# Low parts of the second channel half's outer weights: computed by ScalarE and an accumulating DMA instead of VectorE

A Trainium2 kernel in raw Bass, reviewed for correctness before it was run.

## The reference

~~~python
import numpy as np
import jax
import jax.numpy as jnp
def _softmax(x, axis=-1):
    return jax.nn.softmax(x, axis=axis)
def _gelu(x):
    return jax.nn.gelu(x, approximate=True)
def _silu(x):
    return jax.nn.silu(x)
def _sigmoid(x):
    return jax.nn.sigmoid(x)
def _layernorm(x, axis=-1, eps=1e-5):
    m = jnp.mean(x, axis=axis, keepdims=True)
    v = jnp.var(x, axis=axis, keepdims=True)
    return (x - m) / jnp.sqrt(v + eps)
def _scatter_add(tgt, idx, src, axis=0):
    return tgt.at[idx].add(src)
def _segment_sum(src, seg, n):
    return jax.ops.segment_sum(src, seg, n)
kernel_name = 'mk_conv_seq_d1_conv_nchw256_3f3193'
def setup_inputs(seed: int = 0):
    np.random.seed(seed)
    _w = jnp.asarray
    def _rec_inputs():
        import jax
        import jax.numpy as jnp
        _gk = jax.random.key(seed)
        x = -0.0002023 + 1 * jax.random.normal(jax.random.fold_in(_gk, 1), (32, 256, 28, 28), jnp.float32)
        return x
    x = _rec_inputs()
    def _L0_conv_setup():
        import jax, jax.numpy as jnp
        import numpy as np
        KH = KW = 9
        PAD = KH // 2
        NUM_LEVELS = 2
        ANG_LEVELS = 6
        FACBASE = 2
        NBINS = NUM_LEVELS * ANG_LEVELS
        BH, BW = (4, 3)
        EPS = 1e-05
        DN = ('NCHW', 'OIHW', 'NCHW')
        def _logpolar_masks():
            masks = np.zeros((NBINS, 1, KH, KW), np.float32)
            cy, cx = (KH // 2, KW // 2)
            two_pi = 2.0 * np.pi
            for i in range(KH):
                for j in range(KW):
                    dy, dx = (i - cy, j - cx)
                    r = np.hypot(dy, dx)
                    if r < 1.0:
                        continue
                    lev = int(np.floor(np.log(r) / np.log(FACBASE)))
                    lev = min(max(lev, 0), NUM_LEVELS - 1)
                    th = np.arctan2(dy, dx) % two_pi
                    ang = min(int(th / (two_pi / ANG_LEVELS)), ANG_LEVELS - 1)
                    masks[lev * ANG_LEVELS + ang, 0, i, j] = 1.0
            cnt = masks.sum(axis=(1, 2, 3), keepdims=True)
            return masks / np.maximum(cnt, 1.0)
        _MASKS = _logpolar_masks()
        def log_pooling(x):
            B, C, H, W = x.shape
            k = jnp.asarray(_MASKS, dtype=x.dtype)
            y = jax.lax.conv_general_dilated(x.reshape(B * C, 1, H, W), k, (1, 1), [(PAD, PAD), (PAD, PAD)], dimension_numbers=DN)
            y = y.reshape(B, C, BH, BW, H, W)
            y = y.transpose(0, 1, 4, 2, 5, 3)
            return y.reshape(B, C, BH * H, BW * W)
        key = jax.random.key(seed)
        ks = jax.random.split(key, 4)
        B, C, H, W = (32, 256, 28, 28)
        return {'x': jax.random.normal(ks[0], (B, C, H, W), jnp.float32), 'w_conv1': jax.random.normal(ks[1], (C, C, BH, BW), jnp.float32) * 0.02, 'w_center': jax.random.normal(ks[2], (C, C, 1, 1), jnp.float32) * 0.05, 'b_center': jax.random.normal(ks[3], (C,), jnp.float32) * 0.01, 'gamma': jnp.ones((C,), jnp.float32), 'beta': jnp.zeros((C,), jnp.float32)}
    _L0_conv_all = _L0_conv_setup()
    _L0_conv_in = {k: v for k, v in _L0_conv_all.items() if k in ('w_conv1', 'w_center', 'b_center', 'gamma', 'beta', )}
    del _L0_conv_all
    return {
        "x": x,
        "L0_conv_w_conv1": _L0_conv_in["w_conv1"],
        "L0_conv_w_center": _L0_conv_in["w_center"],
        "L0_conv_b_center": _L0_conv_in["b_center"],
        "L0_conv_gamma": _L0_conv_in["gamma"],
        "L0_conv_beta": _L0_conv_in["beta"],
    }
def reference(x, L0_conv_w_conv1, L0_conv_w_center, L0_conv_b_center, L0_conv_gamma, L0_conv_beta):
    import jax
    import jax.numpy as jnp
    def _L0_conv_ref(x, w_conv1, w_center, b_center, gamma, beta):
        import jax, jax.numpy as jnp
        import numpy as np
        KH = KW = 9
        PAD = KH // 2
        NUM_LEVELS = 2
        ANG_LEVELS = 6
        FACBASE = 2
        NBINS = NUM_LEVELS * ANG_LEVELS
        BH, BW = (4, 3)
        EPS = 1e-05
        DN = ('NCHW', 'OIHW', 'NCHW')
        def _logpolar_masks():
            masks = np.zeros((NBINS, 1, KH, KW), np.float32)
            cy, cx = (KH // 2, KW // 2)
            two_pi = 2.0 * np.pi
            for i in range(KH):
                for j in range(KW):
                    dy, dx = (i - cy, j - cx)
                    r = np.hypot(dy, dx)
                    if r < 1.0:
                        continue
                    lev = int(np.floor(np.log(r) / np.log(FACBASE)))
                    lev = min(max(lev, 0), NUM_LEVELS - 1)
                    th = np.arctan2(dy, dx) % two_pi
                    ang = min(int(th / (two_pi / ANG_LEVELS)), ANG_LEVELS - 1)
                    masks[lev * ANG_LEVELS + ang, 0, i, j] = 1.0
            cnt = masks.sum(axis=(1, 2, 3), keepdims=True)
            return masks / np.maximum(cnt, 1.0)
        _MASKS = _logpolar_masks()
        def log_pooling(x):
            B, C, H, W = x.shape
            k = jnp.asarray(_MASKS, dtype=x.dtype)
            y = jax.lax.conv_general_dilated(x.reshape(B * C, 1, H, W), k, (1, 1), [(PAD, PAD), (PAD, PAD)], dimension_numbers=DN)
            y = y.reshape(B, C, BH, BW, H, W)
            y = y.transpose(0, 1, 4, 2, 5, 3)
            return y.reshape(B, C, BH * H, BW * W)
        xp = log_pooling(x)
        out = jax.lax.conv_general_dilated(xp, w_conv1, (BH, BW), 'VALID', dimension_numbers=DN)
        out = out + jax.lax.conv_general_dilated(x, w_center, (1, 1), 'VALID', dimension_numbers=DN)
        out = out + b_center[None, :, None, None]
        mean = out.mean(axis=(0, 2, 3), keepdims=True)
        var = out.var(axis=(0, 2, 3), keepdims=True)
        out = (out - mean) * jax.lax.rsqrt(var + EPS)
        out = out * gamma[None, :, None, None] + beta[None, :, None, None]
        return jax.nn.relu(out + x)
    def _gn(v, G=32, eps=1e-5):
        B_, C_, H_, W_ = v.shape
        g = v.reshape(B_, G, C_ // G, H_, W_)
        m = jnp.mean(g, axis=(2, 3, 4), keepdims=True)
        s = jnp.var(g, axis=(2, 3, 4), keepdims=True)
        return ((g - m) / jnp.sqrt(s + eps)).reshape(v.shape)
    def _ln_c(v, eps=1e-6):
        m = jnp.mean(v, axis=1, keepdims=True)
        s = jnp.var(v, axis=1, keepdims=True)
        return (v - m) / jnp.sqrt(s + eps)
    def _ln_t(v, eps=1e-5):
        m = jnp.mean(v, axis=-1, keepdims=True)
        s = jnp.var(v, axis=-1, keepdims=True)
        return (v - m) / jnp.sqrt(s + eps)
    def _to_tokens(v):
        B_, C_, H_, W_ = v.shape
        return v.reshape(B_, C_, H_ * W_).transpose(0, 2, 1)
    def _from_tokens(t, like):
        B_, C_, H_, W_ = like.shape
        return t.transpose(0, 2, 1).reshape(B_, C_, H_, W_)
    x = _L0_conv_ref(x, L0_conv_w_conv1, L0_conv_w_center, L0_conv_b_center, L0_conv_gamma, L0_conv_beta)
    return x
_drawn_inputs = setup_inputs
def setup_inputs(seed=0):
    import zlib
    import numpy as np
    out = dict(_drawn_inputs(seed))
    spreads = {'L0_conv_gamma': (1.0, 0.2), 'L0_conv_beta': (0.0, 0.1)}
    factors = {}
    for name, (base, spread) in spreads.items():
        noise = np.random.default_rng([zlib.crc32(name.encode()), seed]).standard_normal(out[name].shape)
        drawn = base * np.exp(spread * noise) if base else spread * noise
        out[name] = jnp.asarray(drawn.astype(out[name].dtype))
    for name, factor in factors.items():
        out[name] = (out[name] * factor).astype(out[name].dtype)
    return out
~~~

## The kernel before

This version passed the check below.

Parts that the change does not touch are left out, as marked.

~~~python
from contextlib import ExitStack
import concourse.bass as bass
import numpy as np
from concourse import mybir
def conv_bn_relu_program(nc, x, x_wide, w_raw, w_side, b_center, gamma, beta, out, y_dram):
    F32 = mybir.dt.float32
    F32R = mybir.dt.float32r
    ALU = mybir.AluOpType
    ACT = mybir.ActivationFunctionType
    AXIS_X = mybir.AxisListType.X
    IMAGES, P, CH, W, H = x.shape
    EDGE, RIM = 2, 4
    TALL_PITCH = H + 2 * RIM
    CHANNELS = P * CH
    HW = H * W
    U = W // 2
    HALF = U * H
    EPS = 1e-5
    SHORTER = HALF - U
    TALL = H + 2
    RAW_A, RAW_C, RAW_D, RAW_F, RAW_MID, RAW_OUTER = 0, 1, 2, 3, 4, 7
    RAW = 13
    TAP_M1, TAP_M2, TAP_C, TAP_D, TAP_F, TAP_A, TAP_OUTER = 0, 3, 6, 7, 8, 9, 10
    TAPS = 16
    INNER_TAPS = TAP_OUTER
    GROUPS = [(TAP_M1, TAP_C, None, 0.25), (TAP_C, TAP_D, RAW_C, 1.0), (TAP_D, TAP_F, RAW_D, 0.5),
# ... lines 27 to 29 left out
    M_GROUP, INNER_GROUPS, FIRST_OUTER_GROUP = 1, 5, 6
    PAIRS = 3
    PAIR_PLACES = [[(1, 0), (0, 0)], [(1, 0), (0, 0)], [(0, 2), (0, 0)]]
    PAIR_SHAPE = [(U - 1, H), (U - 1, H), (U, H - 2)]
    HALF_PLANE = (U - 1) * H
    assert HALF_PLANE == U * (H - 2)
    PAIR = 4 * HALF_PLANE
    ROW3_H, ROW3V_H = H + 4, H + 5
    EDGES = 4
    ROW3_AT, ROW3V_AT = 3, 2
    ROW2_H = ENDS_H = TALL_PITCH
    X_PAD = (W + 2) * H
    BANK = 512
    MBANK = 2 * CH
    ctx = ExitStack()
    with ctx:
        def sb(name, size, dt=F32):
            return ctx.enter_context(nc.sbuf_tensor(name, [P, size], dt))
        def sem(name):
            return ctx.enter_context(nc.semaphore(name))
        def view(buf, first, *dims):
            whole = buf[:, :]
            return bass.AP(whole.tensor, whole.offset + first, [list(whole.ap[0]), *map(list, dims)])
        start_of, end_of, used = {}, {}, [0]
        with ExitStack() as phase1:
            def reused(name, size, dt=F32):
# ... lines 56 to 59 left out
                return phase1.enter_context(nc.sbuf_tensor(name, [P, size], dt))
            w_stage = reused("w_stage", CH * RAW * CHANNELS)
            spare = reused("spare", 10 * CH * HW - CH * RAW * CHANNELS)
            w_first = reused("w_first", 2 * INNER_TAPS * CHANNELS, F32R)
            w_first_outer = reused("w_first_outer", 2 * (TAPS - INNER_TAPS) * CHANNELS, F32R)
            d03 = reused("d03", ROW3_H * (W + 3) + EDGES)
            row2 = reused("row2", (W + 3) * ROW2_H)
            ends = reused("ends", W * ENDS_H)
            INNER = 6 * HALF
            inner_split = reused("inner_split", 2 * INNER, F32R)
            w_inner = reused("w_inner", 2 * INNER_TAPS * CHANNELS, F32R)
            pooled_split = reused("pooled_split", PAIRS * 2 * PAIR, F32R)
            w_outer = reused("w_outer", 2 * (TAPS - INNER_TAPS) * CHANNELS, F32R)
        PLACE = CH * HW
        PART = 16 * PLACE
        assert PART <= start_of["inner_split"]
        phase2 = sb("phase2", PART)
        phase2_rest = sb("phase2_rest", used[0] - PART)
        def reused_view(first, *dims):
            if first < PART:
                return view(phase2, first, *dims)
# ... lines 81 to 85 left out
        INNER_LOW = start_of["inner_split"] + INNER
        POOLED_LOW = start_of["pooled_split"] + PAIR
        def row3(first, *dims):
            return view(d03, ROW3_AT + first, *dims)
        def row3v(first, *dims):
            return reused_view(start_of["pooled_split"] + ROW3V_AT + first, *dims)
        def d_edges():
            return view(d03, 0, (TALL, 2 * U), (TALL - 1, 2))
        def row3v_edges():
            return row3v(-ROW3V_AT, (ROW3V_H, W + 3), (1, EDGES))
        def w_part(c, lo, tap):
            if tap < INNER_TAPS:
                return (w_first, w_inner)[c], (lo * INNER_TAPS + tap) * CHANNELS
            return (w_first_outer, w_outer)[c], (lo * (TAPS - INNER_TAPS) + tap - INNER_TAPS) * CHANNELS
        def w_sums(c, first, n):
            return view((y_stage, spare)[c], first * CHANNELS, (1, n * CHANNELS))
        LAST = IMAGES - 1
        PLACES = used[0] // PLACE
        SLOTS = 1 + PLACES // 2
        assert IMAGES % SLOTS == 0
        ROUNDS = IMAGES // SLOTS
        def places_within(name):
            return end_of[name] // PLACE
        AFTER_STAGE = places_within("spare")
        AFTER_FIRST_INNER = places_within("w_first")
        AFTER_FIRST = places_within("w_first_outer")
        AFTER_SUMS = places_within("ends")
        AFTER_INNER = places_within("w_inner")
        AFTER_PAIR = (start_of["pooled_split"] + 2 * 2 * PAIR) // PLACE
        ALL_PLACES = 2 * (SLOTS - 1)
        def tail_image(round_, d):
            turn = SLOTS * round_ + d
            return {0: LAST, 1: LAST - 1, LAST: 0}.get(turn, turn - 1)
        def y_place(image, first, *dims):
            if isinstance(image, int) and image == LAST - 1:
                return view(phase2, first, *dims)
            return view(y_stage, first, *dims)
        def y_slot(d):
            return y_stage[:, :] if d == 0 else reused_view(2 * (d - 1) * PLACE, (1, PLACE))
        def x_slot(d, o):
            if d == 0:
                return view(x_pad, o * X_PAD + 2 * H, (1, HW))
            return reused_view((2 * d - 1) * PLACE + o * HW, (1, HW))
        def x_slot_whole(d):
            if d == 0:
                return view(x_pad, 2 * H, (X_PAD, CH), (1, HW))
            return reused_view((2 * d - 1) * PLACE, (HW, CH), (1, HW))
        minus_pivot = sb("minus_pivot", CH)
        sums = sb("sums", 2 * CH * IMAGES)
# ... lines 135 to 139 left out
        bet = sb("bet", CH)
        var = sb("var", CH)
        std = sb("std", CH)
        rstd = sb("rstd", CH)
        newton = sb("newton", CH)
        bn_scale = sb("bn_scale", CH)
        bn_shift = sb("bn_shift", CH)
        acc = ctx.enter_context(nc.psum_tensor("acc", [P, 8 * BANK], F32))
        params_loaded = sem("params_loaded")
        w_loaded = [[sem(f"w_loaded{c}{part}") for part in range(2)] for c in range(CH)]
        w_plus_ready = sem("w_plus_ready")
        w_sums_ready = sem("w_sums_ready")
        w_moved = sem("w_moved")
        w_hi_ready = sem("w_hi_ready")
        w_lo_ready = sem("w_lo_ready")
        zeroed = sem("zeroed")
        warmed_up = sem("warmed_up")
        x_loaded = [sem(f"x_loaded{c}") for c in range(CH)]
        d_ready = sem("d_ready")
        v_ready = sem("v_ready")
        inner_hi_ready = sem("inner_hi_ready")
        inner_lo_ready = sem("inner_lo_ready")
        row2_begun = sem("row2_begun")
        row2_ready = sem("row2_ready")
        ends_begun = sem("ends_begun")
        sum_turns = sem("sum_turns")
        row3_ready = sem("row3_ready")
        row3v_ready = sem("row3v_ready")
        box4_ready = sem("box4_ready")
        box3_ready = sem("box3_ready")
        ends_ready = sem("ends_ready")
# ... lines 171 to 192 left out
        WARM_UP = 70
        KINDS = 2
        MOMENTS = KINDS * CH
        FREE = 1
        def wait_from_one(engine, semaphore, count):
            if isinstance(count, int) and count <= 0:
                return
            engine.wait_ge(semaphore, count)
        block = ctx.enter_context(nc.Block())
        ZEROED = 9
        @block.gpsimd
        def _(pool):
# ... lines 205 to 212 left out
            def add_from(image, c, buf, first_column, n_columns):
                return pool.dma_start(view(buf, 0, (1, n_columns * TALL_PITCH)),
                                      x_wide[bass.ds(image, 1), :, c, bass.ds(
                                          (first_column + EDGE) * TALL_PITCH, n_columns * TALL_PITCH)]
                                      .rearrange("n p f -> p (n f)"), accum_op=ALU.add)
            def wait_first(semaphore, count):
                pool.wait_ge(semaphore, count)
                nc.gpsimd.sem_inc(sum_turns, 1)
            def image_sums(image):
                for c in range(CH):
                    s = CH * image + c
                    wait_first(row2_begun, s + 1)
                    add_from(image, c, row2, -1, W + 3).then_inc(row2_ready, 16)
                    wait_first(ends_begun, s + 1)
                    add_from(image, c, ends, 2, W).then_inc(ends_ready, 16)
                    if isinstance(image, int) and c == 0:
                        sum_weights()
            def sum_weights():
                parts = [w_side[:, k, :] for k in range(3)]
                parts += 2 * [w_raw[:, 1, RAW_MID:RAW_MID + 3, :].rearrange("p k o -> p (k o)")]
                pool.dma_start(w_sums(1, 0, 3), parts[0]).then_inc(w_plus_ready, 16)
                for k in range(1, len(parts)):
                    wait_first(w_plus_ready, 16 * k)
                    pool.dma_start(w_sums(1, 0, 3), parts[k], accum_op=ALU.add).then_inc(w_plus_ready, 16)
            image_sums(0)
            with pool.Fori(1, IMAGES) as image:
                image_sums(image)
            for round_ in range(1, ROUNDS):
                for d in range(SLOTS):
                    pool.wait_ge(stored[d], 16 * round_)
                    pool.dma_start(x_slot_whole(d), x[tail_image(round_, d)].rearrange("p c w h -> p c (w h)"))\
                        .then_inc(tail_x_loaded[d], 16)
        @block.sync
        def _(sp):
            def load_x(image, c):
                sp.dma_start(view(x_pad, c * X_PAD + 2 * H, (1, HW)),
                             x[bass.ds(image, 1), :, c].rearrange("n p w h -> p (n w h)"))\
                    .then_inc(x_loaded[c], 16)
            def load_weights(c, part):
                first, end = ((0, RAW_OUTER), (RAW_OUTER, RAW))[part]
                sp.dma_start(view(w_stage, (c * RAW + first) * CHANNELS, (1, (end - first) * CHANNELS)),
                             w_raw[:, c, first:end, :].rearrange("p k o -> p (k o)"))\
                    .then_inc(w_loaded[c][part], 16)
            def image_steps(image, first=False, last=False):
                for c in range(CH):
                    if not last:
                        sp.wait_ge(row3_ready, CH * image + c + 1)
                        sp.wait_ge(v_ready, CH * image + c + 1)
                        sp.wait_ge(ends_begun, CH * image + c + 1)
                        load_x(image + 1, c)
                    if c == 0 and not first and not last:
                        sp.wait_ge(y_ready, CH * image + FREE)
                        sp.dma_start(y_dram[bass.ds(image - 1, 1)].rearrange("n p f -> p (n f)"),
                                     y_stage[:, :]).then_inc(y_saved, 16)
            def load_tail_y(round_, d):
                sp.dma_start(y_slot(d), y_dram[tail_image(round_, d)]).then_inc(tail_loaded[d], 16)
            def load_tail_x(round_, d):
                sp.dma_start(x_slot_whole(d), x[tail_image(round_, d)].rearrange("p c w h -> p c (w h)"))\
                    .then_inc(tail_loaded[d], 16)
            def load_places(first, end):
                for k in range(max(first, 1), min(end, ALL_PLACES)):
                    (load_tail_x if k % 2 else load_tail_y)(0, 1 + k // 2)
            load_x(0, 0)
            load_weights(0, 0)
            sp.wait_ge(row2_ready, 16)
            load_weights(0, 1)
            load_x(0, 1)
            load_weights(1, 0)
            load_weights(1, 1)
            for dst, src in ((bias, b_center), (gam, gamma), (bet, beta)):
                sp.dma_start(dst[:, :], src).then_inc(params_loaded, 16)
            image_steps(0, first=True)
            with sp.Fori(1, LAST - 2) as image:
                image_steps(image)
            image_steps(LAST - 2)
            sp.wait_ge(w_lo_ready, CH * len(GROUPS))
            sp.wait_ge(y_saved, 16 * (LAST - 3))
            load_places(1, 2)
            image_steps(LAST - 1)
            load_places(2, 9)
            image_steps(LAST, last=True)
            sp.wait_ge(y_saved, 16 * (LAST - 1))
            load_places(9, AFTER_STAGE)
            sp.wait_ge(inner_done, CH * IMAGES - 1)
            load_places(AFTER_STAGE, AFTER_FIRST_INNER)
            sp.wait_ge(pooled_done, PAIRS * (CH * IMAGES - 1))
            load_places(AFTER_FIRST_INNER, AFTER_FIRST)
            sp.wait_ge(inner_lo_ready, 2 * CH * IMAGES)
            sp.wait_ge(pooled_ready, PAIRS * CH * IMAGES)
            load_places(AFTER_FIRST, AFTER_SUMS)
            sp.wait_ge(inner_done, CH * IMAGES)
            load_places(AFTER_SUMS, AFTER_INNER)
            sp.wait_ge(pooled_done, PAIRS * CH * IMAGES - 1)
            load_places(AFTER_INNER, AFTER_PAIR)
            sp.wait_ge(pooled_done, PAIRS * CH * IMAGES)
            load_places(AFTER_PAIR, ALL_PLACES)
            for round_ in range(1, ROUNDS):
                for d in range(SLOTS):
                    sp.wait_ge(stored[d], 16 * round_)
                    load_tail_y(round_, d)
            for d in range(SLOTS):
                sp.wait_ge(stored[d], 16 * ROUNDS)
        @block.scalar
        def _(act):
            def split_weights(c, groups):
                for g in groups:
                    a, b, raw, factor = GROUPS[g]
                    if raw is None:
                        act.wait_ge(w_sums_ready, c + 1)
                        source = w_sums(c, 0, b - a)
                    else:
                        act.wait_ge(w_loaded[c][raw >= RAW_OUTER], 16)
                        source = view(w_stage, (c * RAW + raw) * CHANNELS, (1, (b - a) * CHANNELS))
                    dst, at = w_part(c, 0, a)
                    nc.scalar.activation(view(dst, at, (1, (b - a) * CHANNELS)), source, ACT.Copy,
                                         scale=factor).then_inc(w_hi_ready, 1)
            def split_inner(s):
                act.wait_ge(v_ready, s + 1)
                nc.scalar.activation(view(inner_split, 0, (1, SD)), reused_view(INNER_LOW, (1, SD)), ACT.Copy)\
                    .then_inc(inner_hi_ready, 1)
                nc.scalar.activation(view(inner_split, SD, (HALF, 2), (H, U), (1, H)),
                                     view(d03, 2, (U * TALL - 2, 2), (TALL, U), (1, H)), ACT.Copy)\
                    .then_inc(inner_hi_ready, 1)
            def begin_sum(image, c, buf, n_columns, begun):
                act.wait_ge(x_loaded[c], 16 * (image + 1))
                nc.scalar.activation(view(buf, RIM, (TALL_PITCH, n_columns), (1, H)),
                                     view(x_pad, c * X_PAD, (H, n_columns), (1, H)), ACT.Copy).then_inc(begun, 1)
            def begin_row2(image, c):
                begin_sum(image, c, row2, W + 3, row2_begun)
            def begin_ends(image, c):
                begin_sum(image, c, ends, W, ends_begun)
            def split_pooled(s, j):
                act.wait_ge(pooled_ready, PAIRS * s + j + 1)
                nc.scalar.activation(view(pooled_split, 2 * j * PAIR, (1, PAIR)),
                                     reused_view(POOLED_LOW + 2 * j * PAIR, (1, PAIR)), ACT.Copy)\
                    .then_inc(pooled_hi_ready, 1)
            def copy_middle(image):
                act.wait_ge(m_done, image + 1)
                wait_from_one(act, y_measured, MOMENTS * image)
                if isinstance(image, int) and image == LAST:
                    act.wait_ge(y_saved, 16 * (LAST - 1))
                else:
                    wait_from_one(act, y_saved, 16 * image)
                if isinstance(image, int) and image == 0:
                    act.wait_ge(w_lo_ready, CH * len(GROUPS))
                for m in range(2):
                    nc.scalar.activation(y_place(image, m * H, (HW, CH), (2 * H, U), (1, H)),
                                         view(acc, (MBANK + CH * m) * BANK, (BANK, CH), (1, U), (U, H)), ACT.Copy)\
                        .then_inc(m_copied, 1)
            def make_pivot():
                for o in range(CH):
                    act.wait_ge(y_ready, o + 1 + FREE)
                    wait_from_one(act, pivot_ready, o)
                    nc.scalar.activation(unread[:, :], view(y_stage, o * HW, (1, HW)), ACT.Identity,
                                         scale=-1.0 / HW, accum_out=minus_pivot[:, o:o + 1])\
                        .then_inc(pivot_ready, 1)
            def measure(image, o):
                act.wait_ge(y_ready, CH * image + o + 1 + FREE)
                act.wait_ge(pivot_ready, CH)
                for kind, function in enumerate((ACT.Identity, ACT.Square)):
                    wait_from_one(act, y_measured, MOMENTS * image + KINDS * o + kind)
                    nc.scalar.activation(unread[:, :], y_place(image, o * HW, (1, HW)), function,
                                         bias=minus_pivot[:, o:o + 1],
                                         accum_out=sums[:, bass.ds((kind * CH + o) * IMAGES + image, 1)])\
                        .then_inc(y_measured, 1)
            def image_steps(image, first=False, second=False, last=False):
                for c in range(CH):
                    s = CH * image + c
                    if c == 0 and not first:
                        copy_middle(image - 1)
                    split_inner(s)
                    if c == 1 and not first:
                        measure(image - 1, 1)
                    if first:
                        split_weights(c, range(len(GROUPS)))
                        act.wait_ge(warmed_up, 1)
                    following = (image, 1) if c == 0 else (image + 1, 0)
                    ended = last and c == CH - 1
                    split_pooled(s, 0)
                    act.wait_ge(pooled_ready, PAIRS * s + 2)
                    if not ended:
                        begin_row2(*following)
                    split_pooled(s, 1)
                    split_pooled(s, 2)
                    if not ended:
                        begin_ends(*following)
                    if second and c == 0:
                        make_pivot()
                    if c == 0 and not first:
                        measure(image - 1, 0)
            act.sem_inc(m_copied, FREE)
            act.wait_ge(zeroed, 1)
            nc.scalar.activation(std[:, :], std[:, :], ACT.Sqrt)
            act.wait_ge(zeroed, ZEROED)
            begin_row2(0, 0)
            begin_ends(0, 0)
            image_steps(0, first=True)
            image_steps(1, second=True)
            with act.Fori(2, LAST) as image:
                image_steps(image)
            image_steps(LAST, last=True)
            copy_middle(LAST)
            for o in range(CH):
                measure(LAST, o)
            act.wait_ge(var_ready, 1)
            nc.scalar.activation(std[:, :], var[:, :], ACT.Sqrt).then_inc(std_ready, 1)
            act.wait_ge(bn_ready, 1)
            for round_ in range(ROUNDS):
                for d in range(SLOTS):
                    turn = round_ * SLOTS + d
                    for o in range(CH):
                        act.wait_ge(scaled, CH * turn + o + 1)
                        nc.scalar.activation(x_slot(d, o), x_slot(d, o), ACT.Relu,
                                             bias=bn_shift[:, o:o + 1]).then_inc(relu_done, 1)
                    act.wait_ge(relu_done, CH * (turn + 1))
                    act.dma_start(out[tail_image(round_, d)].rearrange("p c w h -> p c (w h)"),
                                  x_slot_whole(d)).then_inc(stored[d], 16)
        @block.vector
        def _(dve):
            add = lambda out_, a, b: nc.vector.tensor_tensor(out_, a, b, ALU.add)
            sub = lambda out_, a, b: nc.vector.tensor_tensor(out_, a, b, ALU.subtract)
            chain = [0]
# ... lines 435 to 438 left out
            def transform_weights(c):
                def raw(k, n=1):
                    return view(w_stage, (c * RAW + k) * CHANNELS, (1, n * CHANNELS))
                def side(k, n=1):
                    return view(y_stage, (3 + k) * CHANNELS, (1, n * CHANNELS))
                dve.wait_ge(w_loaded[c][0], 16)
                if c == 1:
                    dve.wait_ge(w_plus_ready, 5 * 16)
# ... lines 447 to 453 left out
                nc.vector.scalar_tensor_tensor(out=side(2), in0=raw(RAW_C), scalar=2.0, in1=raw(RAW_A),
                                               op0=ALU.mult, op1=ALU.add).then_inc(w_moved, 1)
                dve.wait_ge(w_moved, 1)
                nc.vector.scalar_tensor_tensor(out=view(y_stage, 0, (1, 3 * CHANNELS)), in0=raw(RAW_MID, 3),
# ... lines 458 to 460 left out
                nc.vector.scalar_tensor_tensor(out=side(0, 3), in0=raw(RAW_MID, 3), scalar=-2.0,
                                               in1=side(0, 3), op0=ALU.mult, op1=ALU.add)\
                    .then_inc(w_sums_ready, 1)
            def lo_of_weights(c, groups):
                for g in groups:
                    a, b, raw, factor = GROUPS[g]
                    dve.wait_ge(w_hi_ready, c * len(GROUPS) + g + 1)
                    if raw is None:
                        source = w_sums(c, 0, b - a)
# ... lines 470 to 473 left out
                    nc.vector.scalar_tensor_tensor(
                        out=view(lo, lo_at, (1, (b - a) * CHANNELS)), in0=source, scalar=factor,
                        in1=view(hi, hi_at, (1, (b - a) * CHANNELS)).bitcast(F32),
                        op0=ALU.mult, op1=ALU.subtract).then_inc(w_lo_ready, 1)
            every_other_column = (2 * H, U), (1, H)
            def take_middle(image):
                dve.wait_ge(m_copied, 2 * image + 2 + FREE)
                even, odd = (y_place(image, q * H, (HW, CH), *every_other_column) for q in range(2))
                add(even, even, odd).then_inc(middle_summed, 1)
                dve.wait_ge(middle_summed, image + 1)
                nc.vector.scalar_tensor_tensor(out=odd, in0=odd, scalar=-2.0, in1=even,
                                               op0=ALU.mult, op1=ALU.add).then_inc(middle_taken, 1)
            def take_y(image):
                dve.wait_ge(pooled_done, PAIRS * CH * (image + 1))
                dve.wait_ge(middle_taken, image + 1 + FREE)
                for o in range(CH):
                    y = y_place(image, o * HW, (H, 2), (2 * H, U), (1, H))
                    add(y, view(acc, 2 * o * BANK, (BANK, 2), (H, U), (1, H)), y).then_inc(y_ready, 1)
            def pooled_place(s, j, first, *dims):
                wait_from_one(dve, pooled_done, PAIRS * s - PAIRS + j + 1)
# ... lines 494 to 512 left out
            def differences(image, c):
# ... lines 514 to 524 left out
                dve.wait_ge(d_ready, s + 1)
                add(reused_view(INNER_LOW + VD, (HALF, 2), (H, U), (1, H)),
                    view(d03, 0, (U * TALL + 1, 2), (TALL, U), (1, H)),
                    view(d03, 1, (U * TALL + 1, 2), (TALL, U), (1, H))).then_inc(v_ready, 1)
            def lo_of_sums(s):
                dve.wait_ge(inner_hi_ready, 2 * s + 1)
                sub(view(inner_split, INNER, (1, SD)), reused_view(INNER_LOW, (1, SD)),
                    view(inner_split, 0, (1, SD)).bitcast(F32)).then_inc(inner_lo_ready, 1)
            def lo_of_shifted(s):
# ... lines 534 to 537 left out
            def three_columns(image, c):
# ... lines 539 to 541 left out
                wait_from_one(dve, pooled_done, PAIRS * s - PAIRS + 1)
                if not (isinstance(image, int) and s == 0):
                    nc.vector.memset(row3v_edges(), 0.0)
                dve.wait_ge(inner_lo_ready, 2 * s + 2)
                nc.vector.memset(row3(-ROW3_AT, (ROW3_H, W + 3), (1, EDGES)), 0.0)
                add(row3(1, (ROW3_H, W + 2), (1, H)), view(row2, 4, (ROW2_H, W + 2), (1, H)),
                    columns(c, 0, 1, W + 2)).then_inc(row3_ready, 1)
                dve.wait_ge(row3_ready, s + 1)
                add(row3v(2, (ROW3V_H, W + 2), (1, H + 1)), row3(0, (ROW3_H, W + 2), (1, H + 1)),
                    row3(1, (ROW3_H, W + 2), (1, H + 1))).then_inc(row3v_ready, 1)
            def boxes(s):
                dve.wait_ge(row3v_ready, s + 1)
                three = row3(1, (ROW3_H, W + 2), (1, H + 2))
                add(three, row3v(1, (ROW3V_H, W + 2), (1, H + 2)), three).then_inc(box3_ready, 1)
                dve.wait_ge(box3_ready, s + 1)
                four = row3v(0, (ROW3V_H, W + 2), (1, H + 3))
                add(four, four, row3v(2, (ROW3V_H, W + 2), (1, H + 3))).then_inc(box4_ready, 1)
            def first_sum(s):
                dve.wait_ge(box4_ready, s + 1)
# ... lines 561 to 564 left out
            def third_sum(s):
                dve.wait_ge(ends_ready, 16 * (s + 1))
                short_sum(s, 0)
                short_sum(s, 1).then_inc(pooled_ready, 1)
            def first_image():
                for c in range(CH):
                    differences(0, c)
                    transform_weights(c)
                    lo_of_sums(c)
                    lo_of_weights(c, range(INNER_GROUPS))
                    lo_of_shifted(c)
                    three_columns(0, c)
                    boxes(c)
                    first_sum(c)
                    second_sum(c)
                    lo_of_weights(c, [FIRST_OUTER_GROUP - 1])
                    lo_of_pooled(c, 0)
                    third_sum(c)
                    lo_of_weights(c, range(FIRST_OUTER_GROUP, len(GROUPS)))
                    lo_of_pooled(c, 1)
                    lo_of_pooled(c, 2)
            def image_steps(image, second=False):
                for c in range(CH):
                    s = CH * image + c
                    differences(image, c)
                    if c == 0:
                        take_middle(image - 1)
                    else:
                        lo_of_pooled(s - 1, PAIRS - 1)
                    lo_of_sums(s)
                    lo_of_shifted(s)
                    three_columns(image, c)
                    if second and c == 0:
                        take_y(image - 1)
                    boxes(s)
                    if not second and c == 0:
                        take_y(image - 1)
                    first_sum(s)
# ... lines 603 to 622 left out
            link(sub(var[:, :], totals[:, CH:2 * CH], square[:, :]))
            nc.vector.tensor_scalar(var[:, :], var[:, :], 0.0, EPS, ALU.max, ALU.add).then_inc(var_ready, 1)
            dve.wait_ge(params_loaded, 48)
            dve.wait_ge(pivot_ready, CH)
            link(sub(mean[:, :], totals[:, 0:CH], minus_pivot[:, :]))
            link(add(mean[:, :], mean[:, :], bias[:, :]))
            link(sub(bn_shift[:, :], bias[:, :], mean[:, :]))
            dve.wait_ge(std_ready, 1)
            link(nc.vector.reciprocal(rstd[:, :], std[:, :]))
            link(nc.vector.tensor_tensor(newton[:, :], rstd[:, :], rstd[:, :], ALU.mult))
            link(nc.vector.tensor_tensor(newton[:, :], newton[:, :], var[:, :], ALU.mult))
            link(nc.vector.tensor_scalar(newton[:, :], newton[:, :], -0.5, 1.5, ALU.mult, ALU.add))
            link(nc.vector.tensor_tensor(rstd[:, :], rstd[:, :], newton[:, :], ALU.mult))
            link(nc.vector.tensor_tensor(bn_scale[:, :], rstd[:, :], gam[:, :], ALU.mult))
            link(nc.vector.tensor_tensor(bn_shift[:, :], bn_shift[:, :], bn_scale[:, :], ALU.mult))
            add(bn_shift[:, :], bn_shift[:, :], bet[:, :]).then_inc(bn_ready, 1)
            for round_ in range(ROUNDS):
                for d in range(SLOTS):
                    wait_from_one(dve, tail_loaded[d], 16 * round_ + 32 * (d > 0) - 16 * (d == 1))
                    wait_from_one(dve, tail_x_loaded[d], 16 * round_)
                    for o in range(CH):
                        nc.vector.scalar_tensor_tensor(
                            out=x_slot(d, o), in0=y_slot(d)[:, o * HW:(o + 1) * HW],
                            scalar=bn_scale[:, o:o + 1], in1=x_slot(d, o), op0=ALU.mult, op1=ALU.add)\
                            .then_inc(scaled, 1)
        @block.tensor
        def _(pe):
            def products(c, o, tap, place, buf, hi, lo, *dims, start=False, stop=False):
# ... lines 651 to 656 left out
                return nc.tensor.matmul(place, hi_w, lo_in, start=False, stop=stop)
            pe.wait_ge(zeroed, 2)
            zeros = pooled_split[:, 2 * PAIR:2 * PAIR + HALF]
            for k in range(WARM_UP):
# ... lines 661 to 663 left out
            with pe.Fori(0, IMAGES) as image:
                for c in range(CH):
                    s = CH * image + c
                    pe.wait_ge(w_lo_ready, c * len(GROUPS) + M_GROUP)
                    pe.wait_ge(inner_lo_ready, 2 * s + 1)
                    if c == 0:
                        pe.wait_ge(m_copied, 2 * image + FREE)
                    for m, (tap, data) in enumerate(((TAP_M1, D1), (TAP_M2, D2))):
                        for o in range(CH):
# ... lines 673 to 679 left out
                    if c == CH - 1:
                        last.then_inc(m_done, 1)
                    pe.wait_ge(w_lo_ready, c * len(GROUPS) + INNER_GROUPS)
                    pe.wait_ge(inner_lo_ready, 2 * s + 2)
                    for o in range(CH):
                        if c == 0:
                            pe.wait_ge(y_ready, CH * image + FREE)
                        for q, (with_v, with_d) in enumerate(((TAP_D, TAP_C), (TAP_A, TAP_F))):
                            place = view(acc, (2 * o + q) * BANK, (1, HALF))
                            at = VD + q * HALF
                            products(c, o, with_v, place, inner_split, at, INNER + at, (1, HALF), start=c == 0)
                            at = SD + q * HALF
                            last = products(c, o, with_d, place, inner_split, at, INNER + at, (1, HALF))
                    last.then_inc(inner_done, 1)
                    for j in range(PAIRS):
                        pe.wait_ge(w_lo_ready, c * len(GROUPS) + min(FIRST_OUTER_GROUP + j, len(GROUPS)))
                        pe.wait_ge(pooled_lo_ready, PAIRS * s + j + 1)
                        u, h = PAIR_SHAPE[j]
                        for m, (u0, h0) in enumerate(PAIR_PLACES[j]):
                            for o in range(CH):
                                for q in range(2):
                                    place = view(acc, (2 * o + q) * BANK + u0 * H + h0, (H, u), (1, h))
                                    between, step = (HALF_PLANE, h) if j == 2 else (h, 2 * h)
                                    at = 2 * j * PAIR + m * PAIR // 2 + q * between
                                    last = products(c, o, TAP_OUTER + 2 * j + m, place, pooled_split, at, at + PAIR,
                                                    (step, u), (1, h), stop=c == CH - 1 and j == PAIRS - 1 and m == 1)
                        last.then_inc(pooled_done, 1)
def kernel(x, L0_conv_w_conv1, L0_conv_w_center, L0_conv_b_center, L0_conv_gamma, L0_conv_beta):
    import numpy as np
    import concourse.bacc as bacc
    from concourse import mybir
# ... lines 711 to 717 left out
    by_half = np.arange(channels).reshape(128, halves).T.reshape(-1)
    w_raw = np.ascontiguousarray(w[:, order][:, :, by_half].reshape(128, halves, len(order), channels))
    a, c, d, f = (w_raw[:, 1, k] for k in range(4))
    w_side = np.stack([np.concatenate(part, axis=1) for part in ((d, d, a), (f, a, c), (f, np.zeros_like(a), c))], axis=1)
# ... lines 722 to 737 left out
    args = [nc.dram_tensor(name, a.shape, f32, kind="ExternalInput").ap() for name, a in arrays.items()]
    out = nc.dram_tensor("out", (images, 128, halves, width, height), f32, kind="ExternalOutput").ap()
    y_dram = nc.dram_tensor("y_dram", (images, 128, halves * height * width), f32, kind="Internal").ap()
# ... lines 741 to 745 left out
~~~

## The change

The change takes work off VectorE during the first image. For the second channel half, the low parts of the outer weights are no longer formed by VectorE. ScalarE writes the rounded high part, a full-precision copy in `spare` and the negated high part in the low slot. A GpSimd accumulating DMA then adds the full copy onto the negated one, which leaves the remainder. TensorE waits on a new semaphore for these weights, and the old weight counts shrink to `ALL_LO`.

~~~diff
--- before.py
+++ after.py
@@ -98,8 +98,15 @@
                 return (w_first, w_inner)[c], (lo * INNER_TAPS + tap) * CHANNELS
             return (w_first_outer, w_outer)[c], (lo * (TAPS - INNER_TAPS) + tap - INNER_TAPS) * CHANNELS
         def w_sums(c, first, n):
             return view((y_stage, spare)[c], first * CHANNELS, (1, n * CHANNELS))
+        ALL_LO = len(GROUPS) + INNER_GROUPS
+        def outer_weights(g):
+            a, b = (t - INNER_TAPS for t in GROUPS[g][:2])
+            n = (1, (b - a) * CHANNELS)
+            return (view(w_outer, a * CHANNELS, n),
+                    reused_view(start_of["w_outer"] + (TAPS - INNER_TAPS + a) * CHANNELS, n),
+                    view(spare, (6 + a) * CHANNELS, n))
         LAST = IMAGES - 1
         PLACES = used[0] // PLACE
         SLOTS = 1 + PLACES // 2
         assert IMAGES % SLOTS == 0
@@ -151,8 +158,11 @@
         w_sums_ready = sem("w_sums_ready")
         w_moved = sem("w_moved")
         w_hi_ready = sem("w_hi_ready")
         w_lo_ready = sem("w_lo_ready")
+        w_outer_hi_ready = sem("w_outer_hi_ready")
+        w_outer_begun = sem("w_outer_begun")
+        w_outer_lo_ready = sem("w_outer_lo_ready")
         zeroed = sem("zeroed")
         warmed_up = sem("warmed_up")
         x_loaded = [sem(f"x_loaded{c}") for c in range(CH)]
         d_ready = sem("d_ready")
@@ -224,17 +234,22 @@
                     wait_first(row2_begun, s + 1)
                     add_from(image, c, row2, -1, W + 3).then_inc(row2_ready, 16)
                     wait_first(ends_begun, s + 1)
                     add_from(image, c, ends, 2, W).then_inc(ends_ready, 16)
-                    if isinstance(image, int) and c == 0:
-                        sum_weights()
+                    if isinstance(image, int):
+                        (sum_weights, low_outer_weights)[c]()
             def sum_weights():
                 parts = [w_side[:, k, :] for k in range(3)]
                 parts += 2 * [w_raw[:, 1, RAW_MID:RAW_MID + 3, :].rearrange("p k o -> p (k o)")]
                 pool.dma_start(w_sums(1, 0, 3), parts[0]).then_inc(w_plus_ready, 16)
                 for k in range(1, len(parts)):
                     wait_first(w_plus_ready, 16 * k)
                     pool.dma_start(w_sums(1, 0, 3), parts[k], accum_op=ALU.add).then_inc(w_plus_ready, 16)
+            def low_outer_weights():
+                for g in range(INNER_GROUPS, len(GROUPS)):
+                    high, low, whole = outer_weights(g)
+                    wait_first(w_outer_begun, g - INNER_GROUPS + 1)
+                    pool.dma_start(low, whole, accum_op=ALU.add).then_inc(w_outer_lo_ready, 16)
             image_sums(0)
             with pool.Fori(1, IMAGES) as image:
                 image_sums(image)
             for round_ in range(1, ROUNDS):
@@ -284,9 +299,10 @@
             image_steps(0, first=True)
             with sp.Fori(1, LAST - 2) as image:
                 image_steps(image)
             image_steps(LAST - 2)
-            sp.wait_ge(w_lo_ready, CH * len(GROUPS))
+            sp.wait_ge(w_lo_ready, ALL_LO)
+            sp.wait_ge(w_outer_lo_ready, 32)
             sp.wait_ge(y_saved, 16 * (LAST - 3))
             load_places(1, 2)
             image_steps(LAST - 1)
             load_places(2, 9)
@@ -325,8 +341,17 @@
                         source = view(w_stage, (c * RAW + raw) * CHANNELS, (1, (b - a) * CHANNELS))
                     dst, at = w_part(c, 0, a)
                     nc.scalar.activation(view(dst, at, (1, (b - a) * CHANNELS)), source, ACT.Copy,
                                          scale=factor).then_inc(w_hi_ready, 1)
+            def begin_outer_weights(g):
+                a, b, raw, factor = GROUPS[g]
+                high, low, whole = outer_weights(g)
+                source = view(w_stage, (RAW + raw) * CHANNELS, (1, (b - a) * CHANNELS))
+                act.wait_ge(w_loaded[1][1], 16)
+                nc.scalar.activation(high, source, ACT.Copy, scale=factor).then_inc(w_outer_hi_ready, 1)
+                nc.scalar.activation(whole, source, ACT.Copy, scale=factor)
+                act.wait_ge(w_outer_hi_ready, g - INNER_GROUPS + 1)
+                nc.scalar.activation(low, high.bitcast(F32), ACT.Copy, scale=-1.0).then_inc(w_outer_begun, 1)
             def split_inner(s):
                 act.wait_ge(v_ready, s + 1)
                 nc.scalar.activation(view(inner_split, 0, (1, SD)), reused_view(INNER_LOW, (1, SD)), ACT.Copy)\
                     .then_inc(inner_hi_ready, 1)
@@ -353,9 +378,9 @@
                     act.wait_ge(y_saved, 16 * (LAST - 1))
                 else:
                     wait_from_one(act, y_saved, 16 * image)
                 if isinstance(image, int) and image == 0:
-                    act.wait_ge(w_lo_ready, CH * len(GROUPS))
+                    act.wait_ge(w_lo_ready, ALL_LO)
                 for m in range(2):
                     nc.scalar.activation(y_place(image, m * H, (HW, CH), (2 * H, U), (1, H)),
                                          view(acc, (MBANK + CH * m) * BANK, (BANK, CH), (1, U), (U, H)), ACT.Copy)\
                         .then_inc(m_copied, 1)
@@ -379,14 +404,18 @@
                 for c in range(CH):
                     s = CH * image + c
                     if c == 0 and not first:
                         copy_middle(image - 1)
+                    if first and c == 1:
+                        begin_outer_weights(INNER_GROUPS)
                     split_inner(s)
                     if c == 1 and not first:
                         measure(image - 1, 1)
                     if first:
-                        split_weights(c, range(len(GROUPS)))
+                        split_weights(c, range(len(GROUPS) if c == 0 else INNER_GROUPS))
                         act.wait_ge(warmed_up, 1)
+                    if first and c == 1:
+                        begin_outer_weights(INNER_GROUPS + 1)
                     following = (image, 1) if c == 0 else (image + 1, 0)
                     ended = last and c == CH - 1
                     split_pooled(s, 0)
                     act.wait_ge(pooled_ready, PAIRS * s + 2)
@@ -576,12 +605,14 @@
                     three_columns(0, c)
                     boxes(c)
                     first_sum(c)
                     second_sum(c)
-                    lo_of_weights(c, [FIRST_OUTER_GROUP - 1])
+                    if c == 0:
+                        lo_of_weights(c, [FIRST_OUTER_GROUP - 1])
                     lo_of_pooled(c, 0)
                     third_sum(c)
-                    lo_of_weights(c, range(FIRST_OUTER_GROUP, len(GROUPS)))
+                    if c == 0:
+                        lo_of_weights(c, range(FIRST_OUTER_GROUP, len(GROUPS)))
                     lo_of_pooled(c, 1)
                     lo_of_pooled(c, 2)
             def image_steps(image, second=False):
                 for c in range(CH):
@@ -691,9 +722,12 @@
                             at = SD + q * HALF
                             last = products(c, o, with_d, place, inner_split, at, INNER + at, (1, HALF))
                     last.then_inc(inner_done, 1)
                     for j in range(PAIRS):
-                        pe.wait_ge(w_lo_ready, c * len(GROUPS) + min(FIRST_OUTER_GROUP + j, len(GROUPS)))
+                        if c == 0:
+                            pe.wait_ge(w_lo_ready, min(FIRST_OUTER_GROUP + j, len(GROUPS)))
+                        elif j < 2:
+                            pe.wait_ge(w_outer_lo_ready, 16 * (j + 1))
                         pe.wait_ge(pooled_lo_ready, PAIRS * s + j + 1)
                         u, h = PAIR_SHAPE[j]
                         for m, (u0, h0) in enumerate(PAIR_PLACES[j]):
                             for o in range(CH):
~~~

## The check

The check is the build for the chip, then a run in the instruction-level simulator with its race detector on. The run must end, and the outputs must be finite and agree with the reference within bounds. The ways it can end:

A. it passes
B. a data race: two accesses to the same memory (SBUF, PSUM or DRAM) that nothing orders, a PSUM bank conflict among them
C. a semaphore race: a wait that different increments can meet, or an increment or clear that is not ordered with a wait and can change what the wait sees
D. deadlock or hang: instructions wait on each other for ever, whether the build finds the cycle, the simulator stops, or the run times out
E. NaN or inf turns up in an output or on the way
F. wrong values: finite, but they differ from the reference by more than the check allows
G. a read of memory that was never written or still holds another tile's data, or an access out of bounds
H. the build refuses the kernel: no space, an operand or instruction that the hardware rules do not allow, or a check of the builder such as low-precision accumulation
I. the chip stops the program with an error

## The review, before the run

**Group and count arithmetic.** `min(FIRST_OUTER_GROUP + j, len(GROUPS))` and the six outer taps imply seven groups. Group 5 covers taps 10–11 and group 6 covers taps 12–15.
- `w_hi_ready` receives 7 + 5 increments. VectorE's largest wait for c = 1 is 7 + 4 + 1 = 12, which is met.
- `w_lo_ready` ends at 12, which equals `ALL_LO`. TensorE's c = 1 waits are 8 and 12, both reachable.
- `w_outer_hi_ready` and `w_outer_begun` each reach 2, as waited for. `w_outer_lo_ready` reaches 32.

**Addresses.** `w_part(1, lo, tap)` gives `(lo * 6 + tap - 10) * CHANNELS` in `w_outer`. `high` starts at `a * CHANNELS` and `low` at `(6 + a) * CHANNELS`, so they match. Both groups together fill all six low taps, so no unwritten word is read. `whole` uses `spare` columns 1536 to 3071, while `w_sums(1, 0, 3)` ends at 768 and `spare` holds 9024 floats. No overlap is visible.

**ScalarE chain.** The negating copy reads `high` only after `act.wait_ge(w_outer_hi_ready, g - INNER_GROUPS + 1)`. The write of `whole` has no increment of its own, but the later `w_outer_begun` increment on the same in-order engine covers it. `short_sum(s, 0)` already relies on that pattern on VectorE.

**Reuse in the tail.** SP waits for `ALL_LO` and for `w_outer_lo_ready` at 32 before `load_places(1, 2)`. This covers VectorE's reads of the staging area and the DMAs' reads of `spare`. The total of 32 is unambiguous. `copy_middle(0)` needs only VectorE's use of `y_stage` finished, and 12 still covers that.

**Deadlock.** On Pool, `low_outer_weights` follows the `ends` addition for s = 1. ScalarE signals both `begun` counts before it begins the sums of image 1. Neither signal depends on TensorE's outer products for c = 1. No cycle was found.

**Numerics and build.** The low slot receives w − hi in fp32 through the `phase2_rest` alias, while TensorE reads it as F32R. Any missing rounding affects only the small remainder. Source and destination are both F32, so the accumulate does not cast, and it is issued from GpSimd as required. A builder rule about F32R producers is a small residual risk.

**Least trusted place: the `w_outer_lo_ready` wait at 16.** `low_outer_weights` issues two DMAs, each with `.then_inc(w_outer_lo_ready, 16)`. Before each one it waits only on `w_outer_begun`. Nothing waits for the first DMA to complete before the second is issued.

ScalarE's path from `begin_outer_weights(5)` to `begin_outer_weights(6)` waits on `v_ready`, `w_sums_ready`, `w_loaded`, `warmed_up` and its own `w_outer_hi_ready`. None of these follows from the first DMA landing.

TensorE meanwhile executes `pe.wait_ge(w_outer_lo_ready, 16 * (j + 1))`, so j = 0 waits for 16 and then reads taps 10 and 11. Both DMAs can be in flight, so 16 can be reached by a mixture of their increments, for example 10 from the first and 6 from the second. The Trainium skill's page "DMA: Bandwidth & Descriptors" says that two DMAs in flight on one semaphore make an intermediate count meaningless, and that sharing a queue does not order completions.

In time, the second DMA probably starts well after the first has finished, because ScalarE does much work in between. That is a matter of timing and not an ordering that a race detector can rely on.

The rest of the kernel avoids this shape. `w_loaded[c][part]` and `x_loaded[c]` are separate semaphores. `sum_weights` waits on `w_plus_ready` at `16 * k` before each next DMA. `params_loaded` is waited on only at its total of 48. The passing version therefore gives no evidence that a partial wait over two open DMAs is accepted. If the detector treated the Pool queue as FIFO, this version would pass.

Chances: A 23%, B 5%, C 62%, D 2%, E 1%, F 2%, G 1%, H 3%, I 1%.

Forecast: C

## The result

The version failed with a semaphore race.

~~~text
SemaphoreRace: PE (I-1887) waits for semaphore $112 w_outer_lo_ready >= 16, which can be met by Pool (I-88) (incremented it to 16) and also by Pool (I-91) (incremented it to 32): on hardware the wait may pass after either.
~~~

## The repair

A later version passed the same check. Against the failing version:

~~~diff
--- before.py
+++ after.py
@@ -98,19 +98,19 @@
                 return (w_first, w_inner)[c], (lo * INNER_TAPS + tap) * CHANNELS
             return (w_first_outer, w_outer)[c], (lo * (TAPS - INNER_TAPS) + tap - INNER_TAPS) * CHANNELS
         def w_sums(c, first, n):
             return view((y_stage, spare)[c], first * CHANNELS, (1, n * CHANNELS))
         ALL_LO = len(GROUPS) + INNER_GROUPS
         def outer_weights(g):
             a, b = (t - INNER_TAPS for t in GROUPS[g][:2])
             n = (1, (b - a) * CHANNELS)
             return (view(w_outer, a * CHANNELS, n),
-                    reused_view(start_of["w_outer"] + (TAPS - INNER_TAPS + a) * CHANNELS, n),
+                    view(w_outer, (TAPS - INNER_TAPS + a) * CHANNELS, n),
                     view(spare, (6 + a) * CHANNELS, n))
         LAST = IMAGES - 1
         PLACES = used[0] // PLACE
         SLOTS = 1 + PLACES // 2
         assert IMAGES % SLOTS == 0
         ROUNDS = IMAGES // SLOTS
         def places_within(name):
             return end_of[name] // PLACE
         AFTER_STAGE = places_within("spare")
@@ -155,19 +155,19 @@
         params_loaded = sem("params_loaded")
         w_loaded = [[sem(f"w_loaded{c}{part}") for part in range(2)] for c in range(CH)]
         w_plus_ready = sem("w_plus_ready")
         w_sums_ready = sem("w_sums_ready")
         w_moved = sem("w_moved")
         w_hi_ready = sem("w_hi_ready")
         w_lo_ready = sem("w_lo_ready")
         w_outer_hi_ready = sem("w_outer_hi_ready")
         w_outer_begun = sem("w_outer_begun")
-        w_outer_lo_ready = sem("w_outer_lo_ready")
+        w_outer_lo_ready = [sem(f"w_outer_lo_ready{k}") for k in range(2)]
         zeroed = sem("zeroed")
         warmed_up = sem("warmed_up")
         x_loaded = [sem(f"x_loaded{c}") for c in range(CH)]
         d_ready = sem("d_ready")
         v_ready = sem("v_ready")
         inner_hi_ready = sem("inner_hi_ready")
         inner_lo_ready = sem("inner_lo_ready")
         row2_begun = sem("row2_begun")
         row2_ready = sem("row2_ready")
@@ -242,19 +242,19 @@
                 parts += 2 * [w_raw[:, 1, RAW_MID:RAW_MID + 3, :].rearrange("p k o -> p (k o)")]
                 pool.dma_start(w_sums(1, 0, 3), parts[0]).then_inc(w_plus_ready, 16)
                 for k in range(1, len(parts)):
                     wait_first(w_plus_ready, 16 * k)
                     pool.dma_start(w_sums(1, 0, 3), parts[k], accum_op=ALU.add).then_inc(w_plus_ready, 16)
             def low_outer_weights():
                 for g in range(INNER_GROUPS, len(GROUPS)):
                     high, low, whole = outer_weights(g)
                     wait_first(w_outer_begun, g - INNER_GROUPS + 1)
-                    pool.dma_start(low, whole, accum_op=ALU.add).then_inc(w_outer_lo_ready, 16)
+                    pool.dma_start(low.bitcast(F32), whole, accum_op=ALU.add).then_inc(w_outer_lo_ready[g - INNER_GROUPS], 16)
             image_sums(0)
             with pool.Fori(1, IMAGES) as image:
                 image_sums(image)
             for round_ in range(1, ROUNDS):
                 for d in range(SLOTS):
                     pool.wait_ge(stored[d], 16 * round_)
                     pool.dma_start(x_slot_whole(d), x[tail_image(round_, d)].rearrange("p c w h -> p c (w h)"))\
                         .then_inc(tail_x_loaded[d], 16)
         @block.sync
@@ -295,19 +295,20 @@
             load_weights(1, 0)
             load_weights(1, 1)
             for dst, src in ((bias, b_center), (gam, gamma), (bet, beta)):
                 sp.dma_start(dst[:, :], src).then_inc(params_loaded, 16)
             image_steps(0, first=True)
             with sp.Fori(1, LAST - 2) as image:
                 image_steps(image)
             image_steps(LAST - 2)
             sp.wait_ge(w_lo_ready, ALL_LO)
-            sp.wait_ge(w_outer_lo_ready, 32)
+            for k in range(2):
+                sp.wait_ge(w_outer_lo_ready[k], 16)
             sp.wait_ge(y_saved, 16 * (LAST - 3))
             load_places(1, 2)
             image_steps(LAST - 1)
             load_places(2, 9)
             image_steps(LAST, last=True)
             sp.wait_ge(y_saved, 16 * (LAST - 1))
             load_places(9, AFTER_STAGE)
             sp.wait_ge(inner_done, CH * IMAGES - 1)
             load_places(AFTER_STAGE, AFTER_FIRST_INNER)
@@ -720,19 +721,19 @@
                             at = VD + q * HALF
                             products(c, o, with_v, place, inner_split, at, INNER + at, (1, HALF), start=c == 0)
                             at = SD + q * HALF
                             last = products(c, o, with_d, place, inner_split, at, INNER + at, (1, HALF))
                     last.then_inc(inner_done, 1)
                     for j in range(PAIRS):
                         if c == 0:
                             pe.wait_ge(w_lo_ready, min(FIRST_OUTER_GROUP + j, len(GROUPS)))
                         elif j < 2:
-                            pe.wait_ge(w_outer_lo_ready, 16 * (j + 1))
+                            pe.wait_ge(w_outer_lo_ready[j], 16)
                         pe.wait_ge(pooled_lo_ready, PAIRS * s + j + 1)
                         u, h = PAIR_SHAPE[j]
                         for m, (u0, h0) in enumerate(PAIR_PLACES[j]):
                             for o in range(CH):
                                 for q in range(2):
                                     place = view(acc, (2 * o + q) * BANK + u0 * H + h0, (H, u), (1, h))
                                     between, step = (HALF_PLANE, h) if j == 2 else (h, 2 * h)
                                     at = 2 * j * PAIR + m * PAIR // 2 + q * between
                                     last = products(c, o, TAP_OUTER + 2 * j + m, place, pooled_split, at, at + PAIR,
~~~

## Which parts matter

Each of these was run through the same check:

- only the part of the repair at lines 107 to 107 (from `reused_view(start_of["w_outer"] + (TAPS - INNER_TAPS + a) * CHANNELS, `) of the failing version: failed with a semaphore race, as before
- the repair without its part at lines 107 to 107 (from `reused_view(start_of["w_outer"] + (TAPS - INNER_TAPS + a) * CHANNELS, `) of the failing version: read memory that it had not written, or went out of bounds ("RuntimeError: Attempt to read data for sbuf tensor w_outer (id: 16) accessed memory that's potentially conflicting with /   - phase2_rest (line 47, ")

## Why

**The fault.** `low_outer_weights` issues two accumulating DMAs, and both count on one semaphore:

`pool.dma_start(low, whole, accum_op=ALU.add).then_inc(w_outer_lo_ready, 16)`

Before each DMA, Pool waits only for `wait_first(w_outer_begun, g - INNER_GROUPS + 1)`. That wait shows that ScalarE has prepared the group. It says nothing about the earlier DMA having landed. ScalarE's path between its two `begin_outer_weights` calls does not wait on `w_outer_lo_ready` either.

TensorE waits in the second channel half with `pe.wait_ge(w_outer_lo_ready, 16 * (j + 1))`. With j = 0 this is a wait for 16, after which taps 10 and 11 are read. The semaphore's total is 32, so 16 is an intermediate value.

Both DMAs may be in flight at once, so increments from either can supply the sixteen. The message says this: the wait for `>= 16` can be met by Pool I-88, which brought the count to 16, and also by I-91, which brought it to 32. The wait for 32 at j = 1 is a total and is not ambiguous, and the same holds for SP's wait for 32.

**What removes it.** The repair makes `w_outer_lo_ready` a list of two semaphores. Each DMA increments its own, `w_outer_lo_ready[g - INNER_GROUPS]`, and TensorE waits for `w_outer_lo_ready[j]` to reach 16. Each wait now has a single DMA that can meet it, and 16 is that semaphore's full count. This cures the ordering and does not merely quiet the detector. SP's two waits follow from the split and cover the same two completions as before.

**The line that does not touch the race.** The change from `reused_view(start_of["w_outer"] + ...)` to `view(w_outer, ...)` was run alone, and the semaphore race remained. The repair without that line was run too, and it stopped on a read of `w_outer` that the simulator called "potentially conflicting with" `phase2_rest`. So the failing version held a second fault. ScalarE and the DMA wrote the low slot under the name `phase2_rest`, and TensorE read the same bytes under the name `w_outer`.

The passing code avoids this. `lo_of_sums` reads `reused_view(INNER_LOW, (1, SD))` but writes its result to `view(inner_split, INNER, (1, SD))`, the name that TensorE reads. Both halves of the repair are therefore needed for the check to pass.

**What is not settled.** `low.bitcast(F32)` was not isolated. With the name changed, `low` would be F32R, and the bitcast keeps the DMA from F32 to F32. The run with only the name change has no bitcast and still reached the semaphore race, so the build did not refuse that form. Whether its values would be right is not run.

Other possible cures for the race are not run. One is a Pool wait for the first DMA before the second, as `sum_weights` does with `w_plus_ready`. Another is a TensorE wait for 32 at j = 0.

## On a chip

The race could do harm: the Trainium skill's "DMA: Bandwidth & Descriptors" page says two DMAs in flight on one semaphore can meet the first one's count before it has landed, with stale reads seen on trn2, and here TensorE could then multiply by low parts of which some still hold the negated high part. ScalarE's work between the two DMAs makes the overlap unlikely, but nothing in the code forbids it, and no chip run is shown. The alias refusal looks like the simulator's objection alone, since by the code's offsets both names appear to mean the same bytes.

## The review in hindsight

The forecast was right, and so was the cause. The deciding step was: "Nothing waits for the first DMA to complete before the second is issued." The review set that against TensorE's wait for 16 out of 32, and noted that the other DMAs it looked at have separate semaphores, a wait in between, or a wait at the total alone.

There is one real flaw. The review saw that "The low slot receives w − hi in fp32 through the `phase2_rest` alias, while TensorE reads it as F32R", but examined only the rounding, the cast and a possible builder rule, and gave G 1%. It then concluded: "If the detector treated the Pool queue as FIFO, this version would pass." The repair run without the name change shows otherwise.

The code offered a sign. `lo_of_sums` writes its result back through `inner_split`, at the same bytes that it reads through `reused_view`, before TensorE reads them. The new low slot has no such write under `w_outer`.

## What to carry to other kernels

When several DMAs count on one semaphore, find every wait for less than the total and ask what orders the next DMA behind the earlier one's completion. If nothing does, give each DMA its own semaphore. Where overlapping tensors share bytes, also check that the last write before a read uses the reader's tensor, because this simulator refused a read through another name. A first reported fault can hide a second, so a place that looks odd deserves its own answer.
